# Replacing the block-diagonal widened keys with a plain key copy and half-array matmuls in the scores, the key-state product and the FFN weight staging

A Trainium2 kernel in raw Bass, reviewed for correctness before it was run.

## The reference

~~~python
import numpy as np
import jax
import jax.numpy as jnp
def _softmax(x, axis=-1):
    return jax.nn.softmax(x, axis=axis)
def _gelu(x):
    return jax.nn.gelu(x, approximate=True)
def _silu(x):
    return jax.nn.silu(x)
def _sigmoid(x):
    return jax.nn.sigmoid(x)
def _layernorm(x, axis=-1, eps=1e-05):
    m = jnp.mean(x, axis=axis, keepdims=True)
    v = jnp.var(x, axis=axis, keepdims=True)
    return (x - m) / jnp.sqrt(v + eps)
def _scatter_add(tgt, idx, src, axis=0):
    return tgt.at[idx].add(src)
def _segment_sum(src, seg, n):
    return jax.ops.segment_sum(src, seg, n)
kernel_name = 'mk_sandwich_d1_jaxref_r8_f8dc60'
def setup_inputs(seed: int=0):
    np.random.seed(seed)
    _w = jnp.asarray
    def _L0_attn_setup():
        import jax, jax.numpy as jnp
        import numpy as np
        from jax import lax
        B, S, HID = (4, 256, 256)
        NH, DK, DV = (32, 64, 64)
        KDIM, VDIM = (NH * DK, NH * DV)
        CONV_DIM = 2 * KDIM + VDIM
        K_CONV = 4
        EPS = 1e-06
        def _l2norm(x):
            return x * lax.rsqrt(jnp.sum(x * x, -1, keepdims=True) + EPS)
        key = jax.random.key(seed)
        ks = jax.random.split(key, 8)
        return {'hidden_states': jax.random.normal(ks[0], (B, S, HID), jnp.float32), 'w_qkvz': jax.random.normal(ks[1], (2 * KDIM + 2 * VDIM, HID), jnp.float32) * 0.02, 'w_ba': jax.random.normal(ks[2], (2 * NH, HID), jnp.float32) * 0.02, 'conv_w': jax.random.normal(ks[3], (CONV_DIM, 1, K_CONV), jnp.float32) * 0.5, 'A_log': jnp.log(jax.random.uniform(ks[4], (NH,), jnp.float32, 0.1, 16.0)), 'dt_bias': jnp.ones((NH,), jnp.float32), 'norm_weight': jnp.ones((DV,), jnp.float32), 'w_out': jax.random.normal(ks[5], (HID, VDIM), jnp.float32) * 0.02}
    _L0_attn_in = _L0_attn_setup()
    def _L0_ffn_setup():
        import jax, jax.numpy as jnp
        import numpy as np
        HIDDEN = 256
        INTER = 1024
        BATCH, LOCAL_SEQ = (2, 512)
        key = jax.random.key(seed)
        k1, k2, k3 = jax.random.split(key, 3)
        h_shard = jax.random.normal(k1, (BATCH, LOCAL_SEQ, HIDDEN), dtype=jnp.float32)
        w_gate_up = jax.random.normal(k2, (2 * INTER, HIDDEN), dtype=jnp.float32) * 0.02
        w_down = jax.random.normal(k3, (HIDDEN, INTER), dtype=jnp.float32) * 0.02
        return {'h_shard': h_shard, 'w_gate_up': w_gate_up, 'w_down': w_down}
    _L0_ffn_in = _L0_ffn_setup()
    _d = {'L0_attn_hidden_states': _L0_attn_in['hidden_states'], 'L0_attn_w_qkvz': _L0_attn_in['w_qkvz'], 'L0_attn_w_ba': _L0_attn_in['w_ba'], 'L0_attn_conv_w': _L0_attn_in['conv_w'], 'L0_attn_A_log': _L0_attn_in['A_log'], 'L0_attn_dt_bias': _L0_attn_in['dt_bias'], 'L0_attn_norm_weight': _L0_attn_in['norm_weight'], 'L0_attn_w_out': _L0_attn_in['w_out'], 'L0_ffn_w_gate_up': _L0_ffn_in['w_gate_up'], 'L0_ffn_w_down': _L0_ffn_in['w_down']}
    _x0 = _d['L0_attn_hidden_states']
    _d['L0_attn_hidden_states'] = jax.random.normal(jax.random.fold_in(jax.random.key(seed), 1), (16, 256, 256), dtype=_x0.dtype)
    del _x0
    return _d
def reference(L0_attn_hidden_states, L0_attn_w_qkvz, L0_attn_w_ba, L0_attn_conv_w, L0_attn_A_log, L0_attn_dt_bias, L0_attn_norm_weight, L0_attn_w_out, L0_ffn_w_gate_up, L0_ffn_w_down):
    def _L0_attn_ref(hidden_states, w_qkvz, w_ba, conv_w, A_log, dt_bias, norm_weight, w_out):
        import jax, jax.numpy as jnp
        import numpy as np
        from jax import lax
        B, S, HID = (4, 256, 256)
        NH, DK, DV = (32, 64, 64)
        KDIM, VDIM = (NH * DK, NH * DV)
        CONV_DIM = 2 * KDIM + VDIM
        K_CONV = 4
        EPS = 1e-06
        def _l2norm(x):
            return x * lax.rsqrt(jnp.sum(x * x, -1, keepdims=True) + EPS)
        Bsz, Sl, _ = hidden_states.shape
        qkvz = (hidden_states @ w_qkvz.T).reshape(Bsz, Sl, NH, 2 * DK + 2 * DV)
        q, k, v, z = jnp.split(qkvz, [DK, 2 * DK, 2 * DK + DV], axis=-1)
        ba = (hidden_states @ w_ba.T).reshape(Bsz, Sl, NH, 2)
        b, a = (ba[..., 0], ba[..., 1])
        mixed = jnp.concatenate([q.reshape(Bsz, Sl, -1), k.reshape(Bsz, Sl, -1), v.reshape(Bsz, Sl, -1)], -1)
        mixed = jnp.swapaxes(mixed, 1, 2)
        mixed = lax.conv_general_dilated(mixed, conv_w, (1,), [(K_CONV - 1, 0)], dimension_numbers=('NCH', 'OIH', 'NCH'), feature_group_count=CONV_DIM)
        mixed = jnp.swapaxes(mixed, 1, 2)
        qf, kf, vf = jnp.split(mixed, [KDIM, 2 * KDIM], axis=-1)
        q = qf.reshape(Bsz, Sl, NH, DK)
        k = kf.reshape(Bsz, Sl, NH, DK)
        v = vf.reshape(Bsz, Sl, NH, DV)
        g = -jnp.exp(A_log) * jax.nn.softplus(a + dt_bias)
        beta = jax.nn.sigmoid(b)
        q = _l2norm(q) * DK ** (-0.5)
        k = _l2norm(k)
        qs = jnp.moveaxis(q, 1, 0)
        ks_ = jnp.moveaxis(k, 1, 0)
        vs = jnp.moveaxis(v, 1, 0)
        gs = jnp.moveaxis(g, 1, 0)
        bs = jnp.moveaxis(beta, 1, 0)
        def step(Sstate, xs):
            q_t, k_t, v_t, g_t, b_t = xs
            Sstate = Sstate * jnp.exp(g_t)[..., None, None]
            kv = jnp.einsum('bhk,bhkv->bhv', k_t, Sstate)
            delta = (v_t - kv) * b_t[..., None]
            Sstate = Sstate + k_t[..., :, None] * delta[..., None, :]
            o_t = jnp.einsum('bhk,bhkv->bhv', q_t, Sstate)
            return (Sstate, o_t)
        S0 = jnp.zeros((Bsz, NH, DK, DV), q.dtype)
        _, o = lax.scan(step, S0, (qs, ks_, vs, gs, bs))
        o = jnp.moveaxis(o, 0, 1)
        var = jnp.mean(o * o, -1, keepdims=True)
        o = o * lax.rsqrt(var + EPS) * norm_weight * jax.nn.sigmoid(z)
        return o.reshape(Bsz, Sl, VDIM) @ w_out.T
    def _L0_ffn_ref(h_shard, w_gate_up, w_down):
        import jax, jax.numpy as jnp
        import numpy as np
        HIDDEN = 256
        INTER = 1024
        BATCH, LOCAL_SEQ = (2, 512)
        batch, local_seq, hidden = h_shard.shape
        gate_up = jnp.einsum('bsh,oh->bso', h_shard, w_gate_up)
        gate, up = jnp.split(gate_up, 2, axis=-1)
        h = jax.nn.silu(gate) * up
        out = jnp.einsum('bsi,hi->bsh', h, w_down)
        return out
    x = L0_attn_hidden_states
    x = x + _layernorm(_L0_attn_ref(_layernorm(x, axis=-1), L0_attn_w_qkvz, L0_attn_w_ba, L0_attn_conv_w, L0_attn_A_log, L0_attn_dt_bias, L0_attn_norm_weight, L0_attn_w_out), axis=-1)
    x = x + _layernorm(_L0_ffn_ref(_layernorm(x, axis=-1), L0_ffn_w_gate_up, L0_ffn_w_down), axis=-1)
    return x
_drawn_inputs = setup_inputs
def setup_inputs(seed=0):
    import zlib
    import numpy as np
    out = dict(_drawn_inputs(seed))
    spreads = {'L0_attn_dt_bias': (1.0, 0.6), 'L0_attn_norm_weight': (1.0, 0.2)}
    factors = {}
    for name, (base, spread) in spreads.items():
        noise = np.random.default_rng([zlib.crc32(name.encode()), seed]).standard_normal(out[name].shape)
        drawn = base * np.exp(spread * noise) if base else spread * noise
        out[name] = jnp.asarray(drawn.astype(out[name].dtype))
    for name, factor in factors.items():
        out[name] = (out[name] * factor).astype(out[name].dtype)
    return out
~~~

## The kernel before

This version passed the check below.

Parts that the change does not touch are left out, as marked.

~~~python
from contextlib import ExitStack
import concourse.bass as bass
from concourse import mybir
def gated_delta_sandwich(nc, x, w_qkvz, w_ba, conv_w, a_log, dt_bias, norm_w, w_out, w_gu, w_dn,
                         c_ident, c_masks, c_ones, c_eye, out):
    F32 = mybir.dt.float32
    ALU = mybir.AluOpType
    ACT = mybir.ActivationFunctionType
    AX = mybir.AxisListType
    P = 128
    HID = 256
    HT = HID // P
    TOK = x.shape[0]
    SEQ = 256
    TB = 512
    NSP = TOK // TB
    TT = TB // P
    NHG = 8
    D = 64
    C = 64
    NCH = SEQ // C
    PAIRS = 2
    G = PAIRS * TB // C
    GP = G // PAIRS
    PS = G // NCH
    STEPS = NHG * NSP
    B = 32
    UNITS = 2 * 2 * G
    TAPS = 4
    NH = 32
    INTER = 1024
    IT = INTER // P
    EPS_LN = 1e-5
    EPS_QK = 1e-6
    BIG = 1e18
    ctx = ExitStack()
    with ctx:
        def sb(name, shape):
            return ctx.enter_context(nc.sbuf_tensor(name, shape, F32))
        def sem(name):
            return ctx.enter_context(nc.semaphore(name))
        def scratch(name, shape):
            return nc.dram_tensor(name, shape, F32, kind="Internal").ap()
# ... lines 44 to 55 left out
        xT = sb("xT", [P, HT, TB])
        w_sb = sb("w_sb", [P, HT, 8 * P])
        cw = sb("cw", [P, 6 * TAPS])
        wo = [sb(f"wo{i}", [P, PAIRS, HID]) for i in range(2)]
        gcrow = sb("gcrow", [P, G, C])
        gccol = sb("gccol", [P, G])
        beta = sb("beta", [P, G])
        kq = [sb(f"kq{i}", [P, 2, PAIRS, TB]) for i in range(2)]
        v_c = sb("v_c", [P, PAIRS, TB])
        k_wide = [sb(f"k_wide{i}", [P, G, P]) for i in range(2)]
        kt = [sb(f"kt{i}", [P, G, C]) for i in range(2)]
        z_t = sb("z_t", [P, G, C])
        k_tok = sb("k_tok", [P, G, C])
        v_r = [sb(f"v_r{i}", [P, G, C]) for i in range(2)]
        q_g = [sb(f"q_g{i}", [P, G, C]) for i in range(2)]
        p_t = [sb(f"p_t{i}", [P, G, C]) for i in range(2)]
        l_z = [sb(f"l_z{i}", [P, PAIRS, TB]) for i in range(2)]
        a_mat = [sb(f"a_mat{i}", [P, G, C]) for i in range(2)]
        z_tmp = sb("z_tmp", [P, PAIRS, TB])
# ... lines 75 to 96 left out
        banks = [ctx.enter_context(nc.psum_tensor(f"bank{i}", [P, 512], F32)) for i in range(8)]
# ... lines 98 to 124 left out
        with ExitStack() as s1:
            def sb1(name, shape):
                return s1.enter_context(nc.sbuf_tensor(name, shape, F32))
            def sem1(name):
                return s1.enter_context(nc.semaphore(name))
# ... lines 130 to 152 left out
            CONSTS = 16 * 8
            with nc.Block() as block:
                @block.sync
                def _(sync):
# ... lines 157 to 170 left out
                    def store_norm(j):
                        sp.wait_ge(xT_copied, 2 * j + 2)
                        sp.dma_start(xT_d[j].rearrange("p (h t) -> p h t", h=HT), xs[:, :, :]).then_inc(xT_out, 16)
                    def store_gates(i):
                        sp.wait_ge(col_copied, 4 * i + 4)
# ... lines 176 to 191 left out
                    store_norm(NSP - 1)
                    store_gates(NSP - 2)
                    store_gates(NSP - 1)
                    sp.wait_ge(const_in, CONSTS)
                    sp.wait_ge(xT_out, 16 * NSP)
                    sp.wait_ge(col_out, 32 * NSP)
                    sp.wait_ge(row_out, 16 * NSP)
                @block.gpsimd
                def _(pool):
                    for t in (k_wide[0], k_wide[1], z_t):
                        nc.gpsimd.memset(t[:, :, :], 0.0)
                    nc.gpsimd.memset(acc[:, :, :], 0.0)
                @block.vector
                def _(dve):
                    dve.wait_ge(hd_ready, 1)
                    nc.vector.tensor_scalar(hd[NH:2 * NH, 1:2], hd[NH:2 * NH, 1:2], -1.0, None, ALU.mult) \
                        .then_inc(hd_ready, 1)
                    dve.wait_ge(hd_ready, 2)
                    own = Own(dve, s1_dve)
                    def norm(j):
# ... lines 212 to 224 left out
                    def gates(i):
# ... lines 226 to 240 left out
                        for h in range(2):
                            half = slice(D * h, D * h + D)
                            nc.vector.tensor_copy(btc[half, :, :],
                                                  tok[half, :, h:NH:2].rearrange("p c h -> p h c")).then_inc(col_copied, 1)
                        dve.wait_ge(gc_ready, 2 * i + 1)
                        for h in range(2):
# ... lines 247 to 262 left out
                def _(act):
# ... lines 264 to 274 left out
                    def turned(j):
                        wait(act, xT_out, 16 * j)
                        wait(act, ba_ready, j)
                        for h in range(HT):
                            act.wait_ge(xT_ready, 2 * j + h + 1)
                            nc.scalar.copy(xs[:, h, :], banks[h][:, :]).then_inc(xT_copied, 1)
                    def gates(i):
                        act.wait_ge(ba_ready, i + 1)
# ... lines 283 to 365 left out
            def next(self):
                return Step(self.reg, self.off + 1)
            def at(self, per, k=0):
                return self.off * per + k if self.reg is None else self.reg * (2 * per) + (self.off * per + k)
            def index(self):
                return self.off if self.reg is None else self.reg * 2 + self.off
        with ExitStack() as s2:
            def sems(names):
                return (s2.enter_context(nc.semaphore(n)) for n in names.split())
            xw_in, cw_in, wo_in, gc_in, k_wide_in, a_un_in, z_in, a_d_out, z_d_out = sems(
                "xw_in cw_in wo_in gc_in k_wide_in a_un_in z_in a_d_out z_d_out")
            XW, CW, GCB, WIDE, AUN, ZIN, ADO, ZDO = 32, 16, 64, 32, 48, 64, 64, 32
            proj_full, ktok_full, vtok_full, score_full, p1_full, zoff_full = sems(
                "proj_full ktok_full vtok_full score_full p1_full zoff_full")
            ks_full, zr_full, st_full, o_full, ss_full, op_full, pe_gate2 = sems(
                "ks_full zr_full st_full o_full ss_full op_full pe_gate2")
            tap_done, tap_prod, z_exp, z_log, decay_done, ecol_done, egrow_done, ksq_done, rk_done, wo_done, act_self = sems(
                "tap_done tap_prod z_exp z_log decay_done ecol_done egrow_done ksq_done rk_done wo_done act_self")
            zt_done, p1_done, zoff_done, delta_done, usq_done, var_log, gate_done = sems(
                "zt_done p1_done zoff_done delta_done usq_done var_log gate_done")
            dgc_done, conv_done, sumk_done, cols_done, kt_done, vr_done, mats_done, dve_self = sems(
                "dgc_done conv_done sumk_done cols_done kt_done vr_done mats_done dve_self")
            inv_done, xtop_done, rhs_done, state_done, og_done, acc_done = sems(
                "inv_done xtop_done rhs_done state_done og_done acc_done")
            ADDS = 2 * (TAPS - 1)
            diff_done, decp_done, deca_done, qg_done, qsq_done, z_clamped, comb_done, tap_added = sems(
                "diff_done decp_done deca_done qg_done qsq_done z_clamped comb_done tap_added")
            def grp(t, c):
                return t[:, :, :].rearrange("p (a c) j -> p a c j", c=NCH)[:, :, c, :]
            def col(t):
                return t.rearrange("p (g o) -> p g o", o=1)
            with nc.Block() as block:
                @block.sync
                def _(sync):
                    sp = Held(sync, sp_gate)
                    def load_xw(m):
                        wait(sp, proj_full, m.at(8))
                        sp.dma_start(xT[:, :, :].rearrange("p h t -> p (h t)"), xT_d[m.index() % NSP]).then_inc(xw_in, 16)
                        sp.dma_start(w_sb[:, :, :].rearrange("p h t -> p (h t)"), w_qkvz[m.index() // NSP]) \
                            .then_inc(xw_in, 16)
                        wait(sp, conv_done, m.at(4))
                        wait(sp, tap_prod, m.at(ADDS))
                        sp.dma_start(cw[:, :], conv_w[m.index() // NSP]).then_inc(cw_in, 16)
                    def load_wo(e):
                        wait(sp, op_full, e.at(2, -2))
                        sp.dma_start(wo[e.par][:, :, :].rearrange("p a h -> p (a h)"), w_out[e.index() // NSP]) \
                            .then_inc(wo_in, 16)
                    def load_rest(m):
                        wait(sp, qg_done, m.at(2))
                        wait(sp, cols_done, m.at(1))
                        for h in range(2):
                            src = gcrow_d[m.index() // NSP, :, h, m.index() % NSP, :]
                            sp.dma_start(gcrow[D * h:D * h + D, :, :].rearrange("p (a g) c -> p a (g c)", a=PAIRS),
                                         src.rearrange("(o a) t -> o a t", o=1).broadcast_to([D, PAIRS, TB])) \
                                .then_inc(gc_in, 16)
                        sp.dma_start(gccol[:, :], gccol_d[m.index() // NSP, m.index() % NSP]).then_inc(gc_in, 16)
                        sp.dma_start(beta[:, :], beta_d[m.index() // NSP, m.index() % NSP]).then_inc(gc_in, 16)
                    def widen(dst, src, s):
                        for h in range(2):
                            half = slice(D * h, D * h + D)
                            sp.dma_start(dst[half, :, D * h:D * h + D], src[half]).then_inc(s, 16)
                    def widen_k(m):
                        wait(sp, conv_done, m.at(4, 2))
                        wait(sp, ks_full, m.at(3, -3))
                        wait(sp, score_full, m.at(4, -4))
                        widen(k_wide[m.par], kq[m.par][:, 0, :, :].rearrange("p a (g c) -> p (a g) c", c=C), k_wide_in)
                    def units(m):
                        wait(sp, mats_done, m.at(4, 4))
                        for h in range(2):
                            for k in range(2):
                                u = (2 * h + k) * G
                                sp.dma_start(a_d[u:u + G].rearrange("g i j -> i g j"),
                                             a_mat[m.par][D * h + B * k:D * h + B * k + B, :, B * k:B * k + B]) \
                                    .then_inc(a_d_out, 16)
                        wait(sp, inv_done, m.at(1))
                        sp.wait_ge(a_d_out, m.at(ADO, ADO))
                        for h in range(2):
                            sp.dma_start(a_un[D * h:D * h + D, :, :], a_d).then_inc(a_un_in, 16)
                        wait(sp, zt_done, m.at(1))
                        sp.dma_start(x_un[:, :, :], eye_un[:, :, :]).then_inc(a_un_in, 16)
                    def scatter_z(n):
                        sp.wait_ge(zt_done, n.at(1, 1))
                        for h in range(2):
                            sp.dma_start(z_d[:, h::2, :], t_un[D * h:D * h + D, :, :]).then_inc(z_d_out, 16)
                        wait(sp, zr_full, n.at(4))
                        wait(sp, xtop_done, n.at(1))
                        sp.wait_ge(z_d_out, n.at(ZDO, ZDO))
                        for h in range(2):
                            for k in range(2):
                                u, r = (2 * h + k) * G, D * h + B * k
                                sp.dma_start(z_t[r:r + B, :, B * k:B * k + B],
                                             z_d[u:u + G].rearrange("g i j -> i g j")).then_inc(z_in, 16)
                    def turn(n, e, m, load=True):
                        if e:
                            load_wo(e)
                        if m:
                            widen_k(m)
                        if m and load:
                            load_xw(m.next())
                        if e:
                            scatter_z(e)
                        if m and load:
                            load_rest(m.next())
                        if m:
                            units(m)
                    first = Step(None, 0)
# ... lines 472 to 484 left out
                def _(pool):
                    def differences(m):
                        pool.wait_ge(gc_in, m.at(GCB, GCB))
                        wait(pool, mats_done, m.at(4))
                        nc.gpsimd.tensor_tensor(dec_a[:, :, :], gcrow[:, :, :], col(gccol[:, :]).broadcast_to([P, G, C]),
# ... lines 490 to 547 left out
                def _(act):
# ... lines 549 to 557 left out
                        nc.scalar.activation(gcrow[:, :, :], gcrow[:, :, :], ACT.Exp).then_inc(egrow_done, 1)
                    def tile_out(m, s):
                        act.wait_ge(proj_full, m.at(8, s + 1))
                        if s >= 6:
                            nc.scalar.activation(z_tmp[:, s - 6, :], banks[s % 2][:, :], ACT.Exp, scale=-1.0) \
                                .then_inc(z_exp, 1)
                            return
                        if s == 0:
                            act.wait_ge(cw_in, m.at(CW, CW))
                            wait(act, k_wide_in, m.at(WIDE, -WIDE))
                            wait(act, score_full, m.at(4, -4))
                        elif s == 2:
                            wait(act, qsq_done, m.at(1, -1))
                        elif s == 4:
                            wait(act, vtok_full, m.at(2))
                        dst = v_c[:, s - 4, :] if s >= 4 else kq[m.par][:, s // 2, s % 2, :]
                        nc.scalar.activation(dst, banks[s % 2][:, :], ACT.Identity,
                                             scale=cw[:, s * TAPS + TAPS - 1:s * TAPS + TAPS]).then_inc(tap_done, 1)
                    def products_out(m, s):
# ... lines 577 to 587 left out
                    def square_q(e):
                        wait(act, ss_full, e.at(2))
                        act.wait_ge(tap_added, e.at(ADDS, ADDS))
                        nc.scalar.activation(q_sq[:, :, :], kq[e.par][:, 1, :, :], ACT.Square).then_inc(qsq_done, 1)
                    def scale_wo(e):
                        act.wait_ge(wo_in, e.at(16, 16))
                        nc.scalar.activation(wo[e.par][:, :, :], wo[e.par][:, :, :], ACT.Identity, scale=nw[:, 0:1]) \
                            .then_inc(wo_done, 1)
# ... lines 596 to 648 left out
                    def gates(n):
                        for a in range(PAIRS):
                            act.wait_ge(comb_done, n.at(2, a + 1))
                            nc.scalar.activation(gate[:, a, :], gate[:, a, :], ACT.Exp).then_inc(gate_done, 1)
                    def turn(n, e, m, more=True):
                        if n:
                            join_outer(n)
# ... lines 656 to 713 left out
                def _(dve):
                    own = Own(dve, dve_self)
                    def tail(m):
                        dve.wait_ge(gc_in, m.at(GCB, GCB))
                        nc.vector.tensor_tensor(dgc, gcrow[:, :, C - 1], gccol[:, :], ALU.subtract).then_inc(dgc_done, 1)
                    last_tap = [0]
                    def conv_tap(m, s, d):
# ... lines 721 to 729 left out
                        if d == TAPS - 1:
                            ins.then_inc(conv_done, 1)
                        else:
                            last_tap[0] = own.mark(ins)
# ... lines 734 to 751 left out
                    def between(m, taps, e, columns):
                        ahead = max(len(taps) - len(columns), 0)
                        for i in range(max(len(taps), len(columns))):
# ... lines 755 to 757 left out
                            if e and i >= ahead:
                                if columns[i - ahead] == 0:
                                    dve.wait_ge(a_un_in, e.at(AUN, AUN))
                                    wait(dve, z_d_out, e.at(ZDO))
                                eliminate(columns[i - ahead], tap)
                            else:
# ... lines 764 to 795 left out
                    def matrices(m, s):
                        g = slice(s * NCH, (s + 1) * NCH)
                        dve.wait_ge(score_full, m.at(4, s + 1))
                        src = banks[2 + s % 2][:, :].rearrange("p (g k c) -> p g k c", k=2, c=C)
                        if s == 0:
                            dve.wait_ge(deca_done, m.at(1, 1))
                            dve.wait_ge(decp_done, m.at(1, 1))
                            wait(dve, p1_full, m.at(2, -2))
                            wait(dve, a_d_out, m.at(ADO, -ADO))
                            wait(dve, o_full, m.at(1, -1))
                        nc.vector.tensor_tensor(a_mat[m.par][:, g, :], src[:, :, 0, :], dec_a[:, g, :], ALU.mult)
# ... lines 807 to 852 left out
                    def turn_back(e):
                        dve.wait_ge(z_in, e.at(ZIN, ZIN))
                        wait(dve, zoff_full, e.at(2))
                        nc.vector.transpose(x_top[:, :, :], z_t[:, :, 0:B]).then_inc(xtop_done, 1)
                    TAPS_D = [range(6), range(0), range(12, 15), range(15, 18)]
                    COLS_D = [range(0), range(6), range(9, 15), range(17, 20)]
                    COLS_KS = [range(0), range(6, 9), range(15, 17), range(20, 25)]
                    COLS_LAST = range(25, B - 1)
# ... lines 861 to 904 left out
                def _(pe):
                    def gate_small():
                        pe.sem_inc(pe_gate2, 1)
                    def project(m, s):
                        if s == 0:
                            pe.wait_ge(xw_in, m.at(XW, XW))
                        if s >= 6:
                            pe.wait_ge(conv_done, m.at(4, s - 3))
                        elif s >= 4:
                            pe.wait_ge(tap_prod, m.at(ADDS, (TAPS - 1) * (s - 3)))
                        elif s >= 2:
                            pe.wait_ge(conv_done, m.at(4, s - 1))
                        else:
                            wait(pe, acc_done, m.at(2, s - 5))
# ... lines 919 to 922 left out
                    def k_tokens(m, a):
                        pe.wait_ge(conv_done, m.at(4, 2))
                        wait(pe, mats_done, m.at(4, a - 1))
                        gate_small()
                        for i in range(GP):
                            for h in range(2):
                                half = slice(D * h, D * h + D)
                                ins = nc.tensor.matmul(banks[2 + a][half, i * C:(i + 1) * C],
                                                       kq[m.par][half, 0, a, i * C:(i + 1) * C], eye64[half, :],
                                                       start=True, stop=True)
                        ins.then_inc(ktok_full, 1)
                    def v_tokens(m, a):
                        pe.wait_ge(conv_done, m.at(4, 4))
                        pe.wait_ge(kt_done, m.at(2, a + 1))
                        gate_small()
                        for i in range(GP):
                            for h in range(2):
                                half = slice(D * h, D * h + D)
                                ins = nc.tensor.matmul(banks[2 + a][half, i * C:(i + 1) * C],
                                                       v_c[half, a, i * C:(i + 1) * C], eye64[half, :],
                                                       start=True, stop=True)
                        ins.then_inc(vtok_full, 1)
                    def scores(m, s):
                        if s == 0:
                            pe.wait_ge(k_wide_in, m.at(WIDE, WIDE))
                        if s < 2:
                            pe.wait_ge(vr_done, m.at(2, s + 1))
                        else:
                            pe.wait_ge(mats_done, m.at(4, s - 1))
                        for i in range(NCH):
                            t0 = (s % 2) * SEQ + i * C
                            ins = nc.tensor.matmul(banks[2 + s % 2][:, i * P:(i + 1) * P],
                                                   k_wide[m.par][:, s * NCH + i, :], kq[m.par][:, :, s // 2, t0:t0 + C],
                                                   start=True, stop=True)
                        ins.then_inc(score_full, 1)
                    def join_inner(e):
                        pe.wait_ge(z_in, e.at(ZIN, ZIN))
                        wait(pe, delta_done, e.at(4))
                        wait(pe, state_done, e.at(3))
                        gate_small()
                        for a in range(PAIRS):
                            for i in range(GP):
                                for h in range(2):
                                    top, low = slice(D * h, D * h + B), slice(D * h + B, D * h + D)
                                    ins = nc.tensor.matmul(banks[4 + a][top, i * B:(i + 1) * B],
                                                           a_mat[e.par][low, a * GP + i, 0:B], z_t[low, a * GP + i, B:2 * B],
                                                           start=True, stop=True)
                            ins.then_inc(p1_full, 1)
                    def join_outer(e):
                        pe.wait_ge(xtop_done, e.at(1, 1))
                        gate_small()
                        for a in range(PAIRS):
                            pe.wait_ge(p1_done, e.at(2, a + 1))
                            gate_small()
                            for i in range(GP):
                                for h in range(2):
                                    top = slice(D * h, D * h + B)
                                    ins = nc.tensor.matmul(banks[4 + a][top, i * B:(i + 1) * B],
                                                           x_top[top, a * GP + i, :], p1[top, a * GP + i, :],
                                                           start=True, stop=True)
                            ins.then_inc(zoff_full, 1)
                    def key_state(n, c):
                        pe.wait_ge(state_done, n.at(3, c))
                        for i in range(PS):
                            ins = nc.tensor.matmul(banks[4][:, i * C:(i + 1) * C], k_wide[n.par][:, i * NCH + c, :],
                                                   state[c % 2][:, i, :], start=True, stop=True)
                        ins.then_inc(ks_full, 1)
                    def solve(n, c):
                        if c:
                            pe.wait_ge(rhs_done, n.at(3, c))
                        else:
                            pe.wait_ge(zoff_done, n.at(2, 2))
                        gate_small()
                        for i in range(PS):
                            g = i * NCH + c
                            for h in range(2):
                                half = slice(D * h, D * h + D)
                                ins = nc.tensor.matmul(banks[4][half, 256 + i * C:256 + (i + 1) * C], z_t[half, g, :],
                                                       rhs[half, i, :] if c else v_r[n.par][half, g, :], start=True, stop=True)
                        ins.then_inc(zr_full, 1)
                    def advance(n, c):
# ... lines 1004 to 1043 left out
                    def project_out(n):
                        pe.wait_ge(og_done, n.at(2, 2))
                        pe.wait_ge(wo_done, n.at(1, 1))
                        for k in range(2):
# ... lines 1048 to 1053 left out
                            ins.then_inc(op_full, 1)
                    def turn(n, e, m, more=True):
                        if n:
                            join_outer(n)
# ... lines 1058 to 1101 left out
                    turn(Step(None, STEPS - 4), Step(None, STEPS - 3), Step(None, STEPS - 2))
                    turn(Step(None, STEPS - 3), Step(None, STEPS - 2), Step(None, STEPS - 1), more=False)
                    turn(Step(None, STEPS - 2), Step(None, STEPS - 1), None)
                    turn(Step(None, STEPS - 1), None, None)
        with ExitStack() as s3:
            def sems3(names):
                return (s3.enter_context(nc.semaphore(n)) for n in names.split())
            def flat(t):
                return t[:, :, :].rearrange("p a b -> p (a b)")
            wgu = [flat(k_wide[0]), flat(k_wide[1])]
            wdn = flat(w_sb).rearrange("p (i h) -> p i h", h=HID)
            xt = gcrow[:, :, :].rearrange("p g c -> p (g c)").rearrange("p (t h) -> p t h", h=HID)
            xn = dec_a[:, :, :].rearrange("p g c -> p (g c)").rearrange("p (t h) -> p t h", h=HID)
            at = dec_p[:, :, :].rearrange("p g c -> p (g c)").rearrange("p (t h) -> p t h", h=HID)
            yo = k_tok[:, :, :].rearrange("p g c -> p (g c)").rearrange("p (t h) -> p t h", h=HID)
            xs = q_sq
            sg = [gate[:, 0, :], gate[:, 1, :], z_tmp[:, 0, :]]
            gs = u_sq
            stats = rhs[:, 0, 0:24].rearrange("p (t s) -> p t s", s=6)
            mv = rhs[:, 1, 0:8].rearrange("p (t s) -> p t s", s=2)
            rstd = rhs[:, 2, 0:4]
            def pair(k):
                b = [2, 4, 0][k % 3]
                return banks[b], banks[b + 1]
            def inner(i):
                return kq[i // 4][:, i // 2 % 2, i % 2, :]
            wf_in, xr_in, y_out, x1_done = sems3("wf_in xr_in y_out x1_done")
            var_ready, var_ln, rstd_ready, xn_ready, xT_ready, xT_copied = sems3(
# ... lines 1130 to 1132 left out
            with nc.Block() as block:
                @block.sync
                def _(sync):
                    sp = Held(sync, sp_gate)
                    def load(j):
                        wait(sp, x1_done, j)
                        sp.dma_start(xt, x.rearrange("(s t p) h -> s p t h", p=P, t=TT)[j]).then_inc(xr_in, 16)
                    def store(i):
                        sp.wait_ge(y_done, i + 1)
                        sp.dma_start(out.rearrange("(s t p) h -> s p t h", p=P, t=TT)[i], yo).then_inc(y_out, 16)
                    load(0)
                    for h in range(HT):
                        sp.dma_start(wgu[h], w_gu[:, h, :]).then_inc(wf_in, 16)
                    sp.dma_start(wdn, w_dn).then_inc(wf_in, 16)
                    load(1)
                    with sp.Fori(1, NSP - 1) as i:
                        load(i + 1)
                        store(i - 1)
                    store(NSP - 2)
                    store(NSP - 1)
                    sp.wait_ge(y_out, 16 * NSP)
                def last_norm(i):
# ... lines 1155 to 1160 left out
                def _(act):
# ... lines 1162 to 1166 left out
                    def turned(j):
                        for h in range(HT):
                            act.wait_ge(xT_ready, 2 * j + h + 1)
                            nc.scalar.copy(xs[:, h, :], banks[h][:, :]).then_inc(xT_copied, 1)
                    def exponential(i, k):
                        act.wait_ge(gu_full, i * IT + k + 1)
                        wait(act, h_done, i * IT + max(k - 2, 0))
                        nc.scalar.activation(sg[k % 3], pair(k)[0][:, :], ACT.Exp, scale=-1.0) \
                            .then_inc(g_exp, 1)
                    def turn(i, before=True, after=True):
                        exponential(i, 0)
                        for k in range(IT):
                            s = sg[k % 3]
                            if k < IT - 1:
                                exponential(i, k + 1)
                            act.wait_ge(g_clamped, i * IT + k + 1)
                            nc.scalar.activation(s, s, ACT.Ln, bias=1.0).then_inc(g_log, 1)
                            act.wait_ge(g_log, i * IT + k + 1)
                            nc.scalar.activation(s, s, ACT.Exp, scale=-1.0).then_inc(sig_done, 1)
                            if k == 1 and before:
# ... lines 1187 to 1202 left out
                def _(dve):
# ... lines 1204 to 1207 left out
                    def statistics(srcs):
# ... lines 1209 to 1213 left out
                        nc.vector.tensor_scalar(rstd, mv[:, :, 1], EPS_LN, None, ALU.add).then_inc(var_ready, 1)
                    def normed(dst, srcs, number):
                        dve.wait_ge(rstd_ready, number + 1)
                        for t in range(TT):
# ... lines 1218 to 1243 left out
                    def clamp(i, k):
                        dve.wait_ge(g_exp, i * IT + k + 1)
                        nc.vector.tensor_scalar(sg[k % 3], sg[k % 3], BIG, None, ALU.min).then_inc(g_clamped, 1)
                    def turn(i, before=True, after=True):
                        clamp(i, 0)
                        for k in range(IT):
                            if k < IT - 1:
                                clamp(i, k + 1)
                            dve.wait_ge(sig_done, i * IT + k + 1)
                            kk = own.mark(nc.vector.tensor_tensor(gs[:, k % 2, :], pair(k)[0][:, :], sg[k % 3], ALU.mult))
                            own.need(kk)
# ... lines 1255 to 1279 left out
                    own.turn()
                @block.tensor
                def _(pe):
                    def transposes(j):
                        pe.wait_ge(xn_ready, j + 1)
                        wait(pe, h_done, j * IT - 2)
                        for h in range(HT):
                            for t in range(TT):
                                ins = nc.tensor.transpose(banks[h][:, t * P:(t + 1) * P], xn[:, t, h * P:(h + 1) * P],
                                                          ident[:, :])
                            ins.then_inc(xT_ready, 1)
                    def gate_up(i):
                        pe.wait_ge(xT_copied, 2 * i + 2)
                        for k in range(IT):
                            wait(pe, h_done, i * IT + max(k - 2, 0))
                            for u in range(2):
                                c0 = (u * IT + k) * P
                                for h in range(HT):
                                    ins = nc.tensor.matmul(pair(k)[u][:, :], wgu[h][:, c0:c0 + P], xs[:, h, :],
                                                           start=(h == 0), stop=(h == HT - 1))
                            ins.then_inc(gu_full, 1)
                    def down(i):
                        wait(pe, y_done, i)
                        for t in range(TT):
                            for k in range(IT):
                                if t == 0:
                                    pe.wait_ge(h_done, i * IT + k + 1)
                                ins = nc.tensor.matmul(banks[6 + t // 2][:, (t % 2) * HID:(t % 2 + 1) * HID],
                                                       inner(k)[:, t * P:(t + 1) * P], wdn[:, k, :],
                                                       start=(k == 0), stop=(k == IT - 1))
                            if t % 2:
                                ins.then_inc(dn_full, 1)
                    def turn(i):
                        gate_up(i)
                        transposes(i + 1)
                        down(i)
                    pe.wait_ge(wf_in, 48)
                    transposes(0)
                    turn(0)
                    with pe.Fori(1, NSP - 1) as i:
                        turn(i)
                    gate_up(NSP - 1)
                    down(NSP - 1)
def kernel(L0_attn_hidden_states, L0_attn_w_qkvz, L0_attn_w_ba, L0_attn_conv_w, L0_attn_A_log, L0_attn_dt_bias,
           L0_attn_norm_weight, L0_attn_w_out, L0_ffn_w_gate_up, L0_ffn_w_down):
    import numpy as np
# ... lines 1326 to 1353 left out
    for name, a in named.items():
        a = np.ascontiguousarray(a)
        arrays[f"in_{name}"] = a
        aps.append(nc.dram_tensor(f"in_{name}", a.shape, mb.dt.from_np(a.dtype), kind="ExternalInput").ap())
    aps.append(nc.dram_tensor("out_y", (batch * seq, hid), mb.dt.float32, kind="ExternalOutput").ap())
# ... lines 1359 to 1362 left out
~~~

## The change

The kernel kept each step's keys in two zero-padded `k_wide` buffers of [128, 16, 128], so that one full-array matmul could serve two heads. The change drops the padding. Scores read the keys straight from `kq` with one 64-row matmul per head. Only a compact copy, `k_old`, is kept by a single DMA for the key-state products, which run two turns later. The SBUF this frees removes the aliasing of FFN weights onto `k_wide`, so the gate/up weights move into `v_r` and `q_g`.

~~~diff
--- before.py
+++ after.py
@@ -61,9 +61,9 @@
         gccol = sb("gccol", [P, G])
         beta = sb("beta", [P, G])
         kq = [sb(f"kq{i}", [P, 2, PAIRS, TB]) for i in range(2)]
         v_c = sb("v_c", [P, PAIRS, TB])
-        k_wide = [sb(f"k_wide{i}", [P, G, P]) for i in range(2)]
+        k_old = [sb(f"k_old{i}", [P, G, C]) for i in range(2)]
         kt = [sb(f"kt{i}", [P, G, C]) for i in range(2)]
         z_t = sb("z_t", [P, G, C])
         k_tok = sb("k_tok", [P, G, C])
         v_r = [sb(f"v_r{i}", [P, G, C]) for i in range(2)]
@@ -197,10 +197,9 @@
                     sp.wait_ge(col_out, 32 * NSP)
                     sp.wait_ge(row_out, 16 * NSP)
                 @block.gpsimd
                 def _(pool):
-                    for t in (k_wide[0], k_wide[1], z_t):
-                        nc.gpsimd.memset(t[:, :, :], 0.0)
+                    nc.gpsimd.memset(z_t[:, :, :], 0.0)
                     nc.gpsimd.memset(acc[:, :, :], 0.0)
                 @block.vector
                 def _(dve):
                     dve.wait_ge(hd_ready, 1)
@@ -371,11 +370,11 @@
                 return self.off if self.reg is None else self.reg * 2 + self.off
         with ExitStack() as s2:
             def sems(names):
                 return (s2.enter_context(nc.semaphore(n)) for n in names.split())
-            xw_in, cw_in, wo_in, gc_in, k_wide_in, a_un_in, z_in, a_d_out, z_d_out = sems(
-                "xw_in cw_in wo_in gc_in k_wide_in a_un_in z_in a_d_out z_d_out")
-            XW, CW, GCB, WIDE, AUN, ZIN, ADO, ZDO = 32, 16, 64, 32, 48, 64, 64, 32
+            xw_in, cw_in, wo_in, gc_in, k_old_in, a_un_in, z_in, a_d_out, z_d_out = sems(
+                "xw_in cw_in wo_in gc_in k_old_in a_un_in z_in a_d_out z_d_out")
+            XW, CW, GCB, KOLD, AUN, ZIN, ADO, ZDO = 32, 16, 64, 16, 48, 64, 64, 32
             proj_full, ktok_full, vtok_full, score_full, p1_full, zoff_full = sems(
                 "proj_full ktok_full vtok_full score_full p1_full zoff_full")
             ks_full, zr_full, st_full, o_full, ss_full, op_full, pe_gate2 = sems(
                 "ks_full zr_full st_full o_full ss_full op_full pe_gate2")
@@ -419,17 +418,13 @@
                                          src.rearrange("(o a) t -> o a t", o=1).broadcast_to([D, PAIRS, TB])) \
                                 .then_inc(gc_in, 16)
                         sp.dma_start(gccol[:, :], gccol_d[m.index() // NSP, m.index() % NSP]).then_inc(gc_in, 16)
                         sp.dma_start(beta[:, :], beta_d[m.index() // NSP, m.index() % NSP]).then_inc(gc_in, 16)
-                    def widen(dst, src, s):
-                        for h in range(2):
-                            half = slice(D * h, D * h + D)
-                            sp.dma_start(dst[half, :, D * h:D * h + D], src[half]).then_inc(s, 16)
-                    def widen_k(m):
-                        wait(sp, conv_done, m.at(4, 2))
+                    def keep_k(m):
+                        wait(sp, conv_done, m.at(2, 2))
                         wait(sp, ks_full, m.at(3, -3))
-                        wait(sp, score_full, m.at(4, -4))
-                        widen(k_wide[m.par], kq[m.par][:, 0, :, :].rearrange("p a (g c) -> p (a g) c", c=C), k_wide_in)
+                        sp.dma_start(k_old[m.par][:, :, :].rearrange("p g c -> p (g c)"),
+                                     kq[m.par][:, 0, :, :].rearrange("p a t -> p (a t)")).then_inc(k_old_in, 16)
                     def units(m):
                         wait(sp, mats_done, m.at(4, 4))
                         for h in range(2):
                             for k in range(2):
@@ -458,9 +453,9 @@
                     def turn(n, e, m, load=True):
                         if e:
                             load_wo(e)
                         if m:
-                            widen_k(m)
+                            keep_k(m)
                         if m and load:
                             load_xw(m.next())
                         if e:
                             scatter_z(e)
@@ -563,9 +558,9 @@
                                 .then_inc(z_exp, 1)
                             return
                         if s == 0:
                             act.wait_ge(cw_in, m.at(CW, CW))
-                            wait(act, k_wide_in, m.at(WIDE, -WIDE))
+                            wait(act, k_old_in, m.at(KOLD, -KOLD))
                             wait(act, score_full, m.at(4, -4))
                         elif s == 2:
                             wait(act, qsq_done, m.at(1, -1))
                         elif s == 4:
@@ -942,19 +937,20 @@
                                                        v_c[half, a, i * C:(i + 1) * C], eye64[half, :],
                                                        start=True, stop=True)
                         ins.then_inc(vtok_full, 1)
                     def scores(m, s):
-                        if s == 0:
-                            pe.wait_ge(k_wide_in, m.at(WIDE, WIDE))
                         if s < 2:
                             pe.wait_ge(vr_done, m.at(2, s + 1))
                         else:
                             pe.wait_ge(mats_done, m.at(4, s - 1))
+                        gate_small()
                         for i in range(NCH):
                             t0 = (s % 2) * SEQ + i * C
-                            ins = nc.tensor.matmul(banks[2 + s % 2][:, i * P:(i + 1) * P],
-                                                   k_wide[m.par][:, s * NCH + i, :], kq[m.par][:, :, s // 2, t0:t0 + C],
-                                                   start=True, stop=True)
+                            for h in range(2):
+                                half = slice(D * h, D * h + D)
+                                ins = nc.tensor.matmul(banks[2 + s % 2][half, i * P:(i + 1) * P],
+                                                       kq[m.par][half, 0, s // 2, t0:t0 + C],
+                                                       kq[m.par][half, :, s // 2, t0:t0 + C], start=True, stop=True)
                         ins.then_inc(score_full, 1)
                     def join_inner(e):
                         pe.wait_ge(z_in, e.at(ZIN, ZIN))
                         wait(pe, delta_done, e.at(4))
@@ -981,12 +977,18 @@
                                                            x_top[top, a * GP + i, :], p1[top, a * GP + i, :],
                                                            start=True, stop=True)
                             ins.then_inc(zoff_full, 1)
                     def key_state(n, c):
+                        if c == 1:
+                            pe.wait_ge(k_old_in, n.at(KOLD, KOLD))
                         pe.wait_ge(state_done, n.at(3, c))
+                        gate_small()
                         for i in range(PS):
-                            ins = nc.tensor.matmul(banks[4][:, i * C:(i + 1) * C], k_wide[n.par][:, i * NCH + c, :],
-                                                   state[c % 2][:, i, :], start=True, stop=True)
+                            for h in range(2):
+                                half = slice(D * h, D * h + D)
+                                ins = nc.tensor.matmul(banks[4][half, i * C:(i + 1) * C],
+                                                       k_old[n.par][half, i * NCH + c, :],
+                                                       state[c % 2][half, i, :], start=True, stop=True)
                         ins.then_inc(ks_full, 1)
                     def solve(n, c):
                         if c:
                             pe.wait_ge(rhs_done, n.at(3, c))
@@ -1107,9 +1109,9 @@
             def sems3(names):
                 return (s3.enter_context(nc.semaphore(n)) for n in names.split())
             def flat(t):
                 return t[:, :, :].rearrange("p a b -> p (a b)")
-            wgu = [flat(k_wide[0]), flat(k_wide[1])]
+            wgu = [[flat(v_r[0]), flat(v_r[1])], [flat(q_g[0]), flat(q_g[1])]]
             wdn = flat(w_sb).rearrange("p (i h) -> p i h", h=HID)
             xt = gcrow[:, :, :].rearrange("p g c -> p (g c)").rearrange("p (t h) -> p t h", h=HID)
             xn = dec_a[:, :, :].rearrange("p g c -> p (g c)").rearrange("p (t h) -> p t h", h=HID)
             at = dec_p[:, :, :].rearrange("p g c -> p (g c)").rearrange("p (t h) -> p t h", h=HID)
@@ -1141,9 +1143,10 @@
                         sp.wait_ge(y_done, i + 1)
                         sp.dma_start(out.rearrange("(s t p) h -> s p t h", p=P, t=TT)[i], yo).then_inc(y_out, 16)
                     load(0)
                     for h in range(HT):
-                        sp.dma_start(wgu[h], w_gu[:, h, :]).then_inc(wf_in, 16)
+                        for u in range(2):
+                            sp.dma_start(wgu[h][u], w_gu[:, h, u * INTER:(u + 1) * INTER]).then_inc(wf_in, 16)
                     sp.dma_start(wdn, w_dn).then_inc(wf_in, 16)
                     load(1)
                     with sp.Fori(1, NSP - 1) as i:
                         load(i + 1)
@@ -1292,11 +1295,10 @@
                         pe.wait_ge(xT_copied, 2 * i + 2)
                         for k in range(IT):
                             wait(pe, h_done, i * IT + max(k - 2, 0))
                             for u in range(2):
-                                c0 = (u * IT + k) * P
                                 for h in range(HT):
-                                    ins = nc.tensor.matmul(pair(k)[u][:, :], wgu[h][:, c0:c0 + P], xs[:, h, :],
+                                    ins = nc.tensor.matmul(pair(k)[u][:, :], wgu[h][u][:, k * P:(k + 1) * P], xs[:, h, :],
                                                            start=(h == 0), stop=(h == HT - 1))
                             ins.then_inc(gu_full, 1)
                     def down(i):
                         wait(pe, y_done, i)
@@ -1312,9 +1314,9 @@
                     def turn(i):
                         gate_up(i)
                         transposes(i + 1)
                         down(i)
-                    pe.wait_ge(wf_in, 48)
+                    pe.wait_ge(wf_in, 80)
                     transposes(0)
                     turn(0)
                     with pe.Fori(1, NSP - 1) as i:
                         turn(i)
~~~

## The check

The check is the build for the chip, then a run in the instruction-level simulator with its race detector on. The run must end, and the outputs must be finite and agree with the reference within bounds. The ways it can end:

A. it passes
B. a data race: two accesses to the same memory (SBUF, PSUM or DRAM) that nothing orders, a PSUM bank conflict among them
C. a semaphore race: a wait that different increments can meet, or an increment or clear that is not ordered with a wait and can change what the wait sees
D. deadlock or hang: instructions wait on each other for ever, whether the build finds the cycle, the simulator stops, or the run times out
E. NaN or inf turns up in an output or on the way
F. wrong values: finite, but they differ from the reference by more than the check allows
G. a read of memory that was never written or still holds another tile's data, or an access out of bounds
H. the build refuses the kernel: no space, an operand or instruction that the hardware rules do not allow, or a check of the builder such as low-precision accumulation
I. the chip stops the program with an error

## The review, before the run

**`keep_k`, source side (`kq[m.par][:, 0]`).** ACT writes the keys in `tile_out` (s = 0, 1). DVE adds the remaining taps, and the last tap of each tile does `ins.then_inc(conv_done, 1)`. The DMA in `keep_k` then reads them.

`conv_done` rises by four per step, two for k and two for v. This shows in `pe.wait_ge(conv_done, m.at(4, 2))` in `k_tokens`, `m.at(4, 4)` in `v_tokens`, and `wait(sp, conv_done, m.at(4))` in `load_xw`. The old `widen_k` waited `m.at(4, 2)`. The new line is `wait(sp, conv_done, m.at(2, 2))`.

| m | keys finished at | `keep_k` waits for |
|---|---|---|
| 0 | 2 | 2 |
| 1 | 6 | 4 |
| 2 | 10 | 6 |

At m = 1 the value 4 is reached when step 0's own convolutions end. SP has already seen that in `load_xw` for step 1.

Other orderings at m = 1:
- `wait(sp, ks_full, m.at(3, -3))` asks for 0.
- `load_wo(0)` asks `op_full` for -2.
- The preceding `units(0)` waits on `mats_done` 4 and `a_d_out` 64, which are step 0 events.
- On the writer side, `wait(act, k_old_in, m.at(KOLD, -KOLD))` and the `score_full` wait both ask for 0.

So nothing orders the DMA read of `kq[1][:, 0]` against ACT's first write or DVE's in-place taps of step 1. Projection, evacuation and six taps take several microseconds after the scores. SP needs only the `a_d` round trip before it issues this copy. It would catch partly convolved or never-written keys.

For m ≥ 2 the `ks_full` wait probably hides the slip. `ks_full` of 3(m-1) needs the last `key_state` of step m-2, hence a late `state_done` from DVE. `TAPS_D[0] = range(6)` suggests DVE does the k taps earlier in that turn. That does not help m = 1.

**`k_old`, destination side.** Step m-2 is its last reader, and `ks_full` ≥ 3(m-1) covers it. `key_state` waits `n.at(KOLD, KOLD)` at c = 1, its first call, since `ks_full` counts three per step. Safe.

**`k_old_in` count.** One DMA gives 16 per step, matching `KOLD`. Scores no longer wait on it, so proof that `keep_k(m)` landed no longer reaches SP through them before `keep_k(m+1)`. The Trainium skill's DMA page warns that two transfers in flight on one semaphore can satisfy a wait early. This is a second suspicion, but its first non-zero wait comes only with ACT's first tile of step 2.

**Scores.** The removed `k_wide_in` wait guarded k. PE has already waited `conv_done` 4m+4 in `v_tokens`, so direct reads of k are ordered. The q path never depended on that DMA. Reuse of `kq` by ACT still waits `score_full` and `k_old_in` through step m-2.

**Shapes.** `kq[half, 0, s // 2, t0:t0+C]` is [64, 64]. The moving operand gives 2·64 = 128 columns, which fits `i * P:(i + 1) * P`. Index g = s·4+i equals 8·(s//2) + t0/64. `k_old` flattened as (a t) gives the same g. The block-diagonal product equals the two half products.

**PSUM.** The two heads write partitions 0–63 and 64–127, so `start=True` in one does not clear the other's quadrants (Trainium skill, PSUM page). `k_tokens` already uses this placement with `gate_small()`. Safe.

**FFN weights.** Each `v_r`/`q_g` buffer holds 16·64 = 1024 columns, which is `INTER`. The old `c0 = (u*IT+k)*P` equals u·1024 + k·128. Five DMAs give 80, matching `wait_ge(wf_in, 80)`. The visible phase-3 aliases do not reuse these buffers.

**Memsets and space.** `k_wide` is gone, and its zeros with it; `z_t` and `acc` keep their memsets. SBUF use falls.

**Least trusted:** `wait(sp, conv_done, m.at(2, 2))` at step 1. The race detector should meet the unordered pair on `kq[1]` well before `key_state(1, 1)` uses the copy. If the DMA ran first, it would be a read of memory that was never written, which is ending G.

Chances: A 3%, B 79%, C 5%, D 1%, E 5%, F 2%, G 4%, H 1%, I 0%.

Forecast: B

## The result

The version failed with a data race.

~~~text
RaceCondition: Single-core race (core 0)
READ(kq1) without proper synchronization with prior op WRITE(kq1) which is Activation instruction #101, but this READ is only synchronized with Activation instructions through #98. The current op is SDMA packets on HWDGE queue of SP (qSPDynamicHW) engines 0,1,2,3,4,5,6,7,8,9,10,11,12,13,14,15 (#73 on engine 0).
Prior Instruction I-1491 : ACT Activation wait:S[cw_in]>=32 out=[dt.float32@kq1_set:[[2048, 128], [1, 512]]] in=[dt.float32@bank0_set:[[512, 128], [1, 512]], 0, dt.float32@cw_set+3:[[24, 128], [1, 1]], 0] func=ActivationFunctionType.Identity  update:S[tap_done]++1
Current Instruction I-629 :  SP DMACopy out=[dt.float32@k_old1_set:[[1024, 128], [1, 1024]]] in=[dt.float32@kq1_set:[[2048, 128], [1, 1024]]] queue=qSPDynamicHW mode=Copy oob_is_err=True cce_op=AluOpType.bypass single_packet=False ant_dge_precooked=False  update:S[k_old_in]+=16
~~~

## The repair

A later version passed the same check. Against the failing version:

~~~diff
--- before.py
+++ after.py
@@ -414,19 +414,19 @@
                         wait(sp, cols_done, m.at(1))
                         for h in range(2):
                             src = gcrow_d[m.index() // NSP, :, h, m.index() % NSP, :]
                             sp.dma_start(gcrow[D * h:D * h + D, :, :].rearrange("p (a g) c -> p a (g c)", a=PAIRS),
                                          src.rearrange("(o a) t -> o a t", o=1).broadcast_to([D, PAIRS, TB])) \
                                 .then_inc(gc_in, 16)
                         sp.dma_start(gccol[:, :], gccol_d[m.index() // NSP, m.index() % NSP]).then_inc(gc_in, 16)
                         sp.dma_start(beta[:, :], beta_d[m.index() // NSP, m.index() % NSP]).then_inc(gc_in, 16)
                     def keep_k(m):
-                        wait(sp, conv_done, m.at(2, 2))
+                        wait(sp, conv_done, m.at(4, 2))
                         wait(sp, ks_full, m.at(3, -3))
                         sp.dma_start(k_old[m.par][:, :, :].rearrange("p g c -> p (g c)"),
                                      kq[m.par][:, 0, :, :].rearrange("p a t -> p (a t)")).then_inc(k_old_in, 16)
                     def units(m):
                         wait(sp, mats_done, m.at(4, 4))
                         for h in range(2):
                             for k in range(2):
                                 u = (2 * h + k) * G
                                 sp.dma_start(a_d[u:u + G].rearrange("g i j -> i g j"),
~~~

## Why

**The fault.** `keep_k` copies the keys out of `kq[m.par][:, 0, :, :]` by a DMA from SP. Its guard for that source is `wait(sp, conv_done, m.at(2, 2))`. The removed `widen_k` had `wait(sp, conv_done, m.at(4, 2))` on the same source.

**The rate of the semaphore.** `conv_done` rises by four per step: two for the key tiles, two for the value tiles. The other waits show it: `k_tokens` uses `m.at(4, 2)`, `v_tokens` uses `m.at(4, 4)`, and `load_xw` uses `m.at(4)`. With `Step.at`, the keys of step m are finished at 4m+2, while the new line asks for 2m+2. At m = 0 both are 2, so the first step is right. At m = 1 the line asks for 4 where 6 is needed, and 4 is reached when step 0's own taps end.

**From the numbers to the message.** The write waits `S[cw_in]>=32`. With `CW` = 16, `act.wait_ge(cw_in, m.at(CW, CW))` gives 32 at m = 1. The scale operand `cw_set+3` is column `s * TAPS + TAPS - 1` at s = 0. It is therefore the first key tile of step 1, written to the first 512 columns of `kq1`.

The read covers the first 1024 columns of `kq1` and goes to `k_old1`, so its step is odd. It must be `keep_k` at m = 1. At m = 3 the line already asks for 8, and step 1's convolutions are complete at 8.

Nothing else on SP orders that pair:
- `wait(sp, ks_full, m.at(3, -3))` asks for 0 at m = 1.
- `load_wo` at e = 0 asks for -2.
- The visible waits of the turn before, in `load_xw`, `load_rest` and `units`, are met by step 0 events.

SP therefore knows Activation only up to some earlier point, which the tool gives as #98, and the write is #101.

**The repair.** It is one line: `wait(sp, conv_done, m.at(4, 2))`. At m = 1 SP now waits for 6, that is, step 0's four increments and both key tiles of step 1. Each increment sits on the last DVE tap of a tile, and that tap builds on ACT's write of the tile. The wait therefore covers the ACT write and the in-place taps. This is a cure: the copy now starts only when the keys are complete.

The rest of the change is the same in the failing and the passing version: the half-array matmuls in `scores` and `key_state`, the move of the `k_old_in` wait to `key_state`, the dropped `score_full` wait on SP, the new weight homes in `wgu`, the count of 80 on `wf_in`, and the smaller memset. None of it caused this failure, and it passes the check once the wait is right.

**Not settled.** The run does not show whether step 1's taps or second key tile were finished when the DMA read. The tool names only the first ACT write. For steps from 2 on, the wait is also too low, and `ks_full` may cover it; the DVE and PE turns are partly left out, and the failing run reports only the pair at step 1. What Activation #98 is cannot be counted from the printed code.

## On a chip

The fault could also do harm on a chip: the engines run independently and only semaphores order them, as the Trainium skill's architecture overview states, so the copy in `k_old` could hold stale bytes or partly convolved keys and `key_state` would use them. This rests on that page and on the code; no chip run is shown, and whether the values come out wrong depends on timing.

## The review in hindsight

The review named the line and the letter. The deciding step was to take the rate of `conv_done` from its other waits, four per step, and to tabulate 2m+2 against 4m+2. It saw that m = 0 agrees and that m = 1 asks for a value step 0 already supplies. It then asked what else could hold SP back at m = 1 and found `ks_full` at 0 and `load_wo` at -2. It predicted an unordered pair on `kq[1]` between ACT's first write and the DMA, which is the pair the tool reports.

Its list of SP's earlier waits left out `load_rest` of step 1, issued in the turn before. Those waits, `qg_done` at 2 and `cols_done` at 1, are step 0 events too, so the conclusion stands. Its remark that `ks_full` probably hides the slip from step 2 on was marked as probable and remains open.

## What to carry to other kernels

When a change rewrites a helper that carries a wait, compare the per-step factor with every other wait on the same semaphore, not just the offset. A wrong factor agrees at step 0, so put in step 1 before trusting the line. Then list which other waits of that engine have a value above zero at that step, since lagged ones such as `m.at(3, -3)` protect nothing in the first steps, and see which step's events meet each of them.
